# A change to a kernel

A Trainium2 kernel in raw Bass. Each change is traced through the code before it is run; then its result is given, and at the end why.

## The inputs

From the reference program:

~~~python
kernel_name = 'mk_seq_preln_d1_jaxref_r4_e4cb5b'
~~~

The reference program's inputs, by name, type and shape:

~~~text
L0_attn_x: float32 [8, 1024, 256]
L0_attn_ln1_g: float32 [256]
L0_attn_ln1_b: float32 [256]
L0_attn_ln2_g: float32 [256]
L0_attn_ln2_b: float32 [256]
L0_attn_Wr: float32 [256, 256]
L0_attn_Ww: float32 [256, 256]
L0_attn_Wk: float32 [256, 256]
L0_attn_Wv: float32 [256, 256]
L0_attn_Wo: float32 [256, 256]
L0_attn_time_decay: float32 [256]
L0_attn_time_first: float32 [256]
L0_attn_Wkey: float32 [1024, 256]
L0_attn_Wval: float32 [256, 1024]
L0_attn_Wrec: float32 [256, 256]
L0_ffn_expert_sel: float32 [32, 256]
L0_ffn_keys: float32 [32, 256, 128]
L0_ffn_values: float32 [32, 128, 256]
~~~

## The kernel

This version passes the check below. Parts that the changes do not touch are left out, as marked.

~~~python
from contextlib import ExitStack
import numpy as np
import concourse.bass as bass
from concourse import mybir
F32 = mybir.dt.float32
F32R = mybir.dt.float32r
BF16 = mybir.dt.bfloat16
U32 = mybir.dt.uint32
I32 = mybir.dt.int32
ALU = mybir.AluOpType
ACT = mybir.ActivationFunctionType
AX_X = mybir.AxisListType.X
P = 128
LN_EPS = 1e-5
WKV_EPS = 1e-8
B, S, D, F = 8, 1024, 256, 1024
E, DE, TOPK = 32, 128, 4
N = B * S
TILE = 512
NT = N // TILE
J = TILE // P
KD = D // P
KF = F // P
assert S == 2 * TILE and D == 256
ROW = D + TOPK
BLOCK = 256
SUB = BLOCK // P
MAIN = N - TILE
LIST = MAIN + BLOCK
OVERFLOW = E * LIST
EMPTY = OVERFLOW + TOPK * TILE
LIST_ROWS = EMPTY + BLOCK
assert (TOPK + 1) * (MAIN - TILE + 1) > MAIN * TOPK
RING = 8
UNIT = P
EARLY = ((N - TILE) * TOPK - E * (UNIT - 1)) // UNIT // (SUB * RING) * RING
UNITS = -(-((N * TOPK - E) // UNIT + E) // (SUB * RING)) * SUB * RING
NSTEPS = UNITS // SUB
NBLOCKS = UNITS
OUT_ROWS = N * TOPK
W = KD * DE + D
LOADS = 8
ROUND_FIRST = 6
FILLS = 4
FILL_SP = 16
FILL_RINGS = (E - FILL_SP) // FILLS
HEAD = SUB * RING
# ... lines 48 to 54 stand in the diff
PART = E // LOADS
SPACED = 2 * OUT_ROWS
C_IDENT, C_TRI, C_EXPERT, C_LIST, C_OUTROW, C_BLOCK = 0, 128, 256, 288, 320, 336
C_END = C_BLOCK + UNITS
def after(eng, sem, count):
    if isinstance(count, int) and count <= 0:
        return
    eng.wait_ge(sem, count)
def program(nc, x, w_time, w_out, w_rec, w_key, w_val, ln_params, decay_in, sel_in, expert_in,
            consts_in, out, lists, expert_rows, residual):
    with ExitStack() as whole:
        def sem(name):
            return whole.enter_context(nc.semaphore(name))
        def keep(name, shape, dt=F32):
            return whole.enter_context(nc.sbuf_tensor(name, shape, dt))
        consts = keep("consts", [P, C_END])
        gates = keep("gates", [P, N // P, TOPK])
        list_end = keep("list_end", [P, E])
        count = keep("count", [P, E])
        full = keep("full", [P, E])
        zeros = keep("zeros", [P, ROW])
        ones_bf = keep("ones_bf", [P, P], BF16)
        tri_bf = keep("tri_bf", [P, P], BF16)
        ident = consts[:, C_IDENT:C_IDENT + P]
        HALF = E * W * 4
        arena_at = -(-nc.sbuf_base // 32) * 32
        keep("arena", [P, 2, E * W])
        assert nc.sbuf_base == arena_at + 2 * HALF
        values_hi = nc.alloc_sbuf_tensor_at("values_hi", [P, E, D], F32R, offset=arena_at + HALF - E * D * 4)
        experts_lo = nc.alloc_sbuf_tensor_at("experts_lo", [P, E, W], F32R, offset=arena_at + HALF)
        experts_raw = nc.alloc_sbuf_tensor_at("experts_raw", [P, E, W], F32, offset=arena_at + HALF)
        resid = nc.alloc_sbuf_tensor_at("resid", [P, N // P, D], F32, offset=arena_at)
        assert N // P * D * 4 <= HALF
        assert RESID_AHEAD * RESID_PIECE * D * 4 <= HALF - E * D * 4
        resid_loaded = [sem(f"resid_loaded_{h}") for h in ("ahead", "rest")]
        plan_expert = keep("plan_expert", [P, UNITS], I32)
        plan_row = keep("plan_row", [P, UNITS], I32)
        plan_mark = keep("plan_mark", [P, UNITS])
        fill_row = keep("fill_row", [P, E], I32)
        plan_ready, plan_read = sem("plan_ready"), sem("plan_read")
        rows_odd = keep("rows_odd", [P, J, ROW])
        slot = keep("slot", [P, 2, J * TOPK], U32)
        experts_at = nc.sbuf_base
        plan_scratch_at, experts_end = experts_at + LATE_Y * 4, experts_at + EXPERT_WORDS * 4
        experts_split, filled, last_scattered, area_cleared = (
            sem(n) for n in ("experts_split", "filled", "last_scattered", "area_cleared"))
        scattered = [sem(f"scattered_{h}") for h in ("even", "odd")]
        with ExitStack() as mix:
            mixing = mix_phase(nc, mix, sem, locals())
        sent = [sem(f"sent_{r}") for r in range(RING)]
        y_done = sem("y_done")
        with ExitStack() as experts:
            running = expert_phase(nc, experts, sem, locals())
        with ExitStack() as combine:
            summing = combine_phase(nc, combine, sem, locals())
# ... lines 110 to 138 left out
def mix_phase(nc, mix, sem, g):
    x, out = g["x"], g["out"]
    consts, gates, list_end, zeros = g["consts"], g["gates"], g["list_end"], g["zeros"]
    count, full = g["count"], g["full"]
    ones_bf, tri_bf, ident = g["ones_bf"], g["tri_bf"], g["ident"]
    residual, lists = g["residual"], g["lists"]
    values_hi, experts_lo, experts_raw = g["values_hi"], g["experts_lo"], g["experts_raw"]
    plan_ready, resid, resid_loaded = g["plan_ready"], g["resid"], g["resid_loaded"]
# ... lines 147 to 151 left out
    def sb(name, shape, dt=F32):
        return mix.enter_context(nc.sbuf_tensor(name, shape, dt))
    taken = [0, 0]
    def shared(half, name, shape, dt=F32R):
        start = taken[half]
        taken[half] += int(np.prod(shape)) * 4
# ... lines 158 to 185 left out
    loaded = {n: sem(f"loaded_{n}") for n in "consts t k v o r ln decay sel".split()}
    bias_done = sem("bias_done")
    folded = sem("folded")
    split_hi = sem("split_hi")
    split_lo = sem("split_lo")
    split_rest = sem("split_rest")
    setup_v = sem("setup_v")
# ... lines 193 to 210 left out
    rows = [sb("rows_even", [P, J, ROW]), g["rows_odd"]]
# ... lines 212 to 225 left out
    chosen = sb("chosen", [P, J * TOPK, E])
    mask = sb("mask", [P, J, E], BF16)
    place = sb("place", [P, J, E])
    slot_f = sb("slot_f", [P, J * TOPK])
    out_row = sb("out_row", [P, J, TOPK])
    expert = sb("expert", [P, J, TOPK])
# ... lines 232 to 234 left out
    head_first = sb("head_first", [P, HEAD])
    over = ksq[:, 3, 0:J * E].rearrange("p (j e) -> p j e", j=J)
    upto = sb("upto", [P, E])
    PARTS = 2 * E
    REST = UNITS - HEAD
# ... lines 240 to 244 left out
    column = sb("column", [PARTS, 3])
    scratch_at = [g["plan_scratch_at"]]
    def scratch(name, shape, dt=F32):
        start = scratch_at[0]
        scratch_at[0] += int(np.prod(shape)) * (2 if dt == BF16 else 4)
        assert scratch_at[0] <= g["plan_scratch_at"] + LATE_Y * 4
        return nc.alloc_sbuf_tensor_at(name, [P] + shape, dt, offset=start)
    units, units_upto = (bias_columns[:, 0, n * PARTS:(n + 1) * PARTS] for n in range(2))
    offset, full_late = (bias_columns[:, 1, n * PARTS:(n + 1) * PARTS] for n in range(2))
    diag = scratch("plan_diag", [3, PARTS])[0:PARTS]
    passed = scratch("plan_passed", [REST], BF16)[0:PARTS]
    spread = scratch("plan_spread", [2, P], BF16)[0:PARTS]
    pe_, pb, pf, pt, pr = (scratch(f"plan_{n}", [REST]) for n in "expert_of block_of full_of term row_of".split())
    ps = mix.enter_context(nc.psum_tensor("ps", [P, 8, 512], F32))
    TR, PR, VAL, MISC = 0, 2, 4, 6
    PLAN = 6
    LOGITS = slice(2 * J * E, 3 * J * E)
    def per(n):
        return [sem(s) for s in n.split()]
# ... lines 264 to 285 left out
    experts_loaded = [sem(f"experts_loaded_{n}") for n in range(LOADS)]
# ... lines 287 to 313 left out
    def on_sync(sp):
        sp.dma_start(x_sb[:, 0], x[0:TILE, :].rearrange("(j p) d -> p j d", p=P)).then_inc(x_loaded[0], 16)
        for name, to, source in (("decay", decay[:], "decay_in"), ("ln", ln[:], "ln_params"),
                                 ("t", raw_t[:], "w_time"), ("consts", consts[:], "consts_in"),
# ... lines 318 to 350 left out
    def on_tensor(pe):
        def transposes(dst, src, k, ready):
            for j in range(J):
                mm = pe.transpose(ps[:, dst + k, j * P:(j + 1) * P], src[:, j, k * P:(k + 1) * P], ident)
# ... lines 355 to 369 left out
        def step(t, p, pair):
# ... lines 371 to 373 left out
            def second_transposes():
                if has_u:
                    for j in range(J):
                        pe.wait_ge(xn2_ready, J * U + j + 1)
                        for k in range(KD):
                            mm = pe.transpose(ps[:, TR + k, j * P:(j + 1) * P], xn2[:, j, k * P:(k + 1) * P], ident)
                            if j == J - 1:
                                mm.then_inc(t2_ready, 1)
            def branch_transposes():
                if has_v:
# ... lines 384 to 386 left out
                    for j in range(J):
                        for m in range(KD):
                            at = (j % 2) * D + m * P
                            mm = pe.transpose(ps[:, MISC + j // 2, at:at + P], th_c[:, m, j * P:(j + 1) * P], ident)
                    mm.then_inc(cmt_ready, 1)
            if isinstance(t, int) and t == 0:
                pe.wait_ge(loaded["ln"], 16)
                pe.wait_ge(loaded["t"], 16)
                for m in range(8):
                    if m == 5:
                        pe.wait_ge(loaded["consts"], 16)
# ... lines 398 to 559 left out
    def plan_sums(pe):
        pe.wait_ge(plan_counts, 1)
        for n, lhs in enumerate((ones_bf[0:PARTS, :], spread[:, 0, :])):
            pe.matmul(ps[:, PLAN + n, 0:REST], lhs, passed[:], start=True, stop=True)
        pe.matmul(ps[:, PLAN, REST:512], spread[:, 1, :], passed[:, 0:512 - REST], start=True, stop=True)
        pe.matmul(ps[:, PLAN + 1, REST:3 * REST - 512], spread[:, 1, :], passed[:, 512 - REST:REST],
                  start=True, stop=True).then_inc(plan_counts, 1)
    def on_scalar(act):
# ... lines 568 to 571 left out
        def ln_apply(n, dst, src, tile, ready):
            act.wait_ge(rs_ready[n], tile + 1)
            for j in range(J):
                ins = act.activation(dst[:, j, 0:D], src[:, j, :], ACT.Identity, scale=rs[:, n, j:j + 1],
                                     bias=shift_n[:, n, j:j + 1])
            ins.then_inc(ready, 1)
        def step(t, p, pair):
# ... lines 579 to 582 left out
            if isinstance(t, int) and t == 0:
# ... lines 584 to 587 left out
                for k in range(KD):
                    ins = act.activation(wt_hi[:, :, k, :], raw_t[:, :, k, :], ACT.Identity,
                                         scale=ln[:, 0, k:k + 1])
                ins.then_inc(split_hi, 1)
# ... lines 592 to 662 left out
            if has_v:
                landed(act, scattered, p, pair, 4, J * TOPK)
# ... lines 665 to 682 left out
            if has_u:
                for m in range(KD):
# ... lines 685 to 687 left out
                    ins = act.activation(th_c[:, m, :], ps[:, MISC + m, :], ACT.Tanh, scale=0.5,
                                         bias=rec_bias[:, m:m + 1])
                ins.then_inc(thc_ready, 1)
# ... lines 691 to 704 left out
        def round_experts(first, end):
            act.wait_ge(val_ready, NT)
            for n in range(first, end):
                act.wait_ge(experts_loaded[n], 16)
                act.activation(values_hi[:, part(n), :], experts_raw[:, part(n), KD * DE:],
                               ACT.Copy).then_inc(experts_rounded, 1)
        run(act, step)
    over_step = sem("over_step")
    place_summed = sem("place_summed")
    plan = []
    def on_vector(dve):
        def settled(s, n):
            settled_on(dve, s, n)
        def ln_stats(n, src, tile):
            after(dve, rs_ready[n], tile)
            for j in range(J):
                ins = dve.bn_stats(stats[:, n, j, :], src[:, j, :])
            ins.then_inc(stats_ready[n], 1)
        def ln_aggr(n, tile):
            settled(stats_ready[n], tile + 1)
            for j in range(J):
                ins = dve.bn_aggr(mv[:, n, j, :], stats[:, n, j, :])
            ins.then_inc(mv_ready[n], 1)
        def lo1(tile):
            for k in range(KD):
                dve.wait_ge(hi1_ready, 2 * tile + k + 1)
                dve.tensor_tensor(xn1t_lo[:, k, :], ps[:, TR + k, :], xn1t_hi[:, k, :].bitcast(F32),
                                  ALU.subtract).then_inc(xn1t_ready, 1)
        def split(hi, lo, raw, n):
            dve.wait_ge(split_hi, n + 1)
            dve.tensor_tensor(lo[:], raw[:], hi[:].bitcast(F32),
                              ALU.subtract).then_inc(split_lo, 1)
        def split_experts(first, end):
            for n in range(first, end):
                dve.wait_ge(experts_rounded, n + 1)
                dve.tensor_tensor(experts_lo[:, part(n), KD * DE:], experts_raw[:, part(n), KD * DE:],
                                  values_hi[:, part(n), :].bitcast(F32),
                                  ALU.subtract).then_inc(experts_split, 1)
# ... lines 743 to 748 left out
        def step(t, p, pair):
# ... lines 750 to 752 left out
            if isinstance(t, int) and t == 0:
# ... lines 754 to 764 left out
                for k in range(KD):
                    ins = dve.scalar_tensor_tensor(wt_lo[:, :, k, :], raw_t[:, :, k, :], ln[:, 0, k:k + 1],
                                                   wt_hi[:, :, k, :].bitcast(F32), ALU.mult, ALU.subtract)
                ins.then_inc(split_lo, 1)
# ... lines 769 to 773 left out
                dve.wait_ge(loaded["consts"], 16)
                dve.tensor_copy(tri_bf[:], consts[:, C_TRI:C_TRI + P])
                dve.tensor_copy(list_end[:], consts[:, C_LIST:C_LIST + E])
                dve.tensor_copy(out_row[:], consts[:, C_OUTROW:C_OUTROW + J * TOPK]
# ... lines 778 to 781 left out
            def x1_sum():
                dve.wait_ge(xx_ready, V + 1)
                dve.wait_ge(cmt_ready, V + 1)
                for h in range(2):
                    half = xp[:, p, 2 * h:2 * h + 2, :].rearrange("p j d -> p (j d)")
                    ins = dve.tensor_tensor(half, ps[:, MISC + h, :], half, ALU.add)
                ins.then_inc(x1_ready, 1)
# ... lines 789 to 791 left out
            def gated():
                dve.wait_ge(thc_ready, V + 1)
                dve.wait_ge(val_ready, V + 1)
                for m in range(KD):
                    ins = dve.scalar_tensor_tensor(th_c[:, m, :], th_c[:, m, :], 1.0, ps[:, VAL + m, :],
                                                   ALU.add, ALU.mult)
                ins.then_inc(cm_ready, 1)
            if has_v and not closing:
                gated()
            if has_u:
# ... lines 802 to 804 left out
                for j in range(J):
                    ins = dve.scalar_tensor_tensor(
                        xp[:, 1 - p, j, :], xn1[:, 1 - p, j, :], ratio[:, 1 - p, j:j + 1],
                        ps[:, MISC + j // 2, (j % 2) * D:(j % 2 + 1) * D], ALU.mult, ALU.add)
                ins.then_inc(xp_ready, 1)
# ... lines 810 to 817 left out
            if has_t:
                for m in range(KD):
                    dve.wait_ge(u_ready, 2 * t + m + 1)
                    dve.wait_ge(proj_ready, 8 * t + m + 5)
                    dve.tensor_tensor(u[:, m, :], ps[:, PR + m, :], u[:, m, :],
                                      ALU.subtract).then_inc(ku_ready, 1)
            if has_u:
                for k in range(KD):
                    dve.wait_ge(hi2_ready, 2 * U + k + 1)
                    dve.tensor_tensor(xn2t_lo[:, k, :], ps[:, TR + k, :], xn2t_hi[:, k, :].bitcast(F32),
                                      ALU.subtract).then_inc(xn2t_ready, 1)
            if closing:
                x1_sum()
            if has_t:
                for m in range(KD):
                    dve.wait_ge(e_ready, 2 * t + m + 1)
                    dve.wait_ge(proj_ready, 8 * t + m + 7)
                    dve.scalar_tensor_tensor(num[:, m, :], ps[:, VAL + m, :], bias_t[:, 6 + m:7 + m],
                                             den[:, m, :], ALU.add, ALU.mult).then_inc(ev_ready, 1)
# ... lines 837 to 841 left out
            def k_rest(m):
                if has_u:
                    dve.wait_ge(ksq_ready, KF * U + m + 1)
                    dve.wait_ge(khi_ready, KF * U + m + 1)
                    dve.tensor_tensor(k_lo[:, m, :], ksq[:, m % KRING, :], k_hi[:, m, :].bitcast(F32),
                                      ALU.subtract).then_inc(klo_ready, 1)
            def scan(which, buf, m, before, ready):
# ... lines 849 to 853 left out
                dve.tensor_tensor_scan(buf[:, m, :], decay[:, m:m + 1].broadcast_to([P, TILE]),
                                       buf[:, m, :], 0.0 if p == 0 else carry[:, which, m:m + 1],
                                       ALU.mult, ALU.add).then_inc(ready, 1)
# ... lines 857 to 869 left out
            def y_low():
                if has_t:
                    for m in range(KD):
                        dve.wait_ge(yhi_ready, 2 * t + m + 1)
                        dve.tensor_tensor(y_lo[:, m, :], th_r[:, m, :], y_hi[:, m, :].bitcast(F32),
                                          ALU.subtract).then_inc(y_ready, 1)
            def numerators():
                if has_t:
                    dve.wait_ge(num_ready, 2 * t + 2)
                    for m in range(KD):
                        dve.scalar_tensor_tensor(th_r[:, m, :], th_r[:, m, :], 1.0, num[:, m, :],
                                                 ALU.add, ALU.mult).then_inc(thn_ready, 1)
# ... lines 882 to 905 left out
            if isinstance(t, int) and t == 0:
                for raw in (raw_k, raw_r):
                    for k in range(KD):
                        ins = dve.tensor_scalar(raw[:, k, :], raw[:, k, :], ln[:, 2, k:k + 1], None, ALU.mult)
                    ins.then_inc(folded, 1)
# ... lines 911 to 915 left out
        def route(t, p, pair, V):
# ... lines 917 to 921 left out
            for j in range(J):
                ins = dve.max(top8[:, j, :], gate[:, j, :])
            ins.then_inc(route_step, 1)
            settled(route_step, RS * V + 2)
            for j in range(J):
                ins = dve.max_index(top8_at[:, j, :], top8[:, j, :], gate[:, j, :])
            ins.then_inc(route_step, 1)
            dve.tensor_copy(gates[:, bass.ds(V * J, J), :], top8[:, :, 0:TOPK])
            after_route(3)
            dve.tensor_copy(expert[:], top8_at[:, :, 0:TOPK]).then_inc(route_step, 1)
            after_route(4)
            landed(dve, scattered, p, pair, 4, J * TOPK)
            dve.scalar_tensor_tensor(rows[p][:, :, D:ROW], expert[:], float(SPACED), out_row[:],
                                     ALU.mult, ALU.add).then_inc(route_step, 1)
            after_route(5)
            dve.tensor_scalar(out_row[:], out_row[:], float(TILE * TOPK), None, ALU.add)
            after(dve, placed_ready, V)
            dve.tensor_tensor(
                chosen[:].rearrange("p (j k) e -> p j k e", j=J),
                consts[:, C_EXPERT:C_EXPERT + E].unsqueeze(1).unsqueeze(1).broadcast_to([P, J, TOPK, E]),
                expert[:].unsqueeze(3).broadcast_to([P, J, TOPK, E]),
                ALU.is_equal).then_inc(route_step, 1)
            after_route(6)
            with nc.allow_low_precision(reason="counts of 0 and 1 are exact"):
                dve.tensor_reduce(mask[:], chosen[:].rearrange("p (j k) e -> p j e k", j=J), AX_X,
                                  ALU.add).then_inc(mask_ready, 1)
        def route_slots(t, p, pair, V):
            dve.wait_ge(rank_ready, V + 1)
            dve.tensor_tensor(place[:], ps[:, PR, 0:J * E].rearrange("p (j e) -> p j e", j=J),
                              list_end[:].unsqueeze(1).broadcast_to([P, J, E]),
                              ALU.add).then_inc(place_ready, 1)
            dve.wait_ge(place_ready, V + 1)
            dve.tensor_tensor(list_end[:], ps[:, PR, J * E:(J + 1) * E], list_end[:],
                              ALU.add).then_inc(rank_used, 1)
            if isinstance(t, int) and V == NT - 1:
                overflow()
            elif isinstance(V, int) and V >= NT - 3:
                dve.wait_ge(place_ready, V + 1)
                dve.tensor_tensor(chosen[:].rearrange("p (j k) e -> p j k e", j=J),
                                  chosen[:].rearrange("p (j k) e -> p j k e", j=J),
                                  place[:].unsqueeze(2).broadcast_to([P, J, TOPK, E]),
                                  ALU.mult).then_inc(placed_ready, 1)
            dve.wait_ge(placed_ready, V + 1)
            dve.tensor_reduce(slot_f[:], chosen[:], AX_X, ALU.add).then_inc(place_summed, 1)
            dve.wait_ge(place_summed, V + 1)
            landed(dve, scattered, p, pair, 4, J * TOPK)
# ... lines 968 to 970 left out
        def over_chain():
            n = [0]
            def chained(ins):
                n[0] += 1
                ins.then_inc(over_step, 1)
# ... lines 976 to 978 left out
        def overflow_homes():
            first = consts[:, C_LIST:C_LIST + E]
            dve.wait_ge(rank_used, NT - 1)
            dve.tensor_scalar(full_from[:], first, float(MAIN), None, ALU.add)
            chained_over(dve.tensor_tensor(count[:], list_end[:], first, ALU.subtract))
            chained_over(dve.tensor_scalar(full[:], count[:], float(MAIN - TILE), None, ALU.is_gt))
            chained_over(dve.tensor_tensor_scan(full_before[:], zeros[:, 0:E], full[:], 0.0, ALU.add, ALU.add))
            chained_over(dve.tensor_tensor(full_before[:], full_before[:], full[:], ALU.subtract))
            chained_over(dve.tensor_scalar(shift[:], full_before[:], float(TILE), float(OVERFLOW - MAIN),
                                           ALU.mult, ALU.add))
            chained_over(dve.tensor_tensor(shift[:], shift[:], first, ALU.subtract))
# ... lines 990 to 996 left out
            chained_over(dve.tensor_copy(full_late[:, E:PARTS], full[:]))
        def overflow():
            dve.wait_ge(place_ready, NT)
            chained_over(dve.tensor_tensor(over[:], place[:], full_from[:].unsqueeze(1).broadcast_to([P, J, E]),
                                           ALU.is_ge))
            chained_over(dve.tensor_tensor(over[:], over[:], shift[:].unsqueeze(1).broadcast_to([P, J, E]),
                                           ALU.mult))
            dve.tensor_tensor(place[:], place[:], over[:], ALU.add).then_inc(over_done, 1)
            dve.wait_ge(over_done, 1)
            dve.tensor_tensor(chosen[:].rearrange("p (j k) e -> p j k e", j=J),
                              chosen[:].rearrange("p (j k) e -> p j k e", j=J),
                              place[:].unsqueeze(2).broadcast_to([P, J, TOPK, E]),
                              ALU.mult).then_inc(placed_ready, 1)
        def list_ends():
            first = consts[:, C_LIST:C_LIST + E]
            dve.wait_ge(rank_used, NT)
            chained_over(dve.tensor_tensor(count[:], list_end[:], first, ALU.subtract))
            chained_over(dve.tensor_scalar(upto[:], count[:], float(MAIN), None, ALU.min))
            dve.tensor_tensor(fill_row[:], upto[:], first, ALU.add).then_inc(plan_ready, 1)
        n = [0]
        def chained(ins):
            n[0] += 1
            ins.then_inc(plan_step, 1)
            dve.wait_ge(plan_step, n[0])
        def plan_head():
            passing = chosen[:, 0:HEAD, :]
            at = [P, HEAD, E]
            unit = consts[:, C_BLOCK:C_BLOCK + HEAD]
            dve.wait_ge(slot_ready, NT - 1)
            chained(dve.tensor_tensor_scan(upto[:], zeros[:, 0:E], early[:], 0.0, ALU.add, ALU.add))
            chained(dve.tensor_tensor(passing, unit.unsqueeze(2).broadcast_to(at),
                                      upto[:].unsqueeze(1).broadcast_to(at), ALU.is_ge))
            chained(dve.tensor_reduce(slot_f[:], passing, AX_X, ALU.add))
            dve.tensor_copy(plan_expert[:, 0:HEAD], slot_f[:])
            dve.tensor_scalar(plan_mark[:, 0:HEAD], slot_f[:], 1.0, float(SPACED), ALU.add, ALU.mult)
            chained(dve.tensor_tensor(passing, passing, upto[:].unsqueeze(1).broadcast_to(at), ALU.mult))
            chained(dve.tensor_reduce(head_first[:], passing, AX_X, ALU.max))
            dve.tensor_scalar(slot_f[:], slot_f[:], float(LIST), None, ALU.mult)
            chained(dve.tensor_tensor(head_first[:], unit, head_first[:], ALU.subtract))
            chained(dve.scalar_tensor_tensor(plan_row[:, 0:HEAD], head_first[:], float(UNIT), slot_f[:],
                                             ALU.mult, ALU.add))
        def plan_begin(dve):
            dve.wait_ge(plan_ready, LIST_ENDS)
            chained(dve.tensor_scalar(blocks_i[:], count[:], float(UNIT - 1), None, ALU.add))
            chained(dve.tensor_scalar(blocks_i[:], blocks_i[:], UNIT.bit_length() - 1, None,
                                      ALU.logical_shift_right))
            chained(dve.tensor_copy(blocks[:], blocks_i[:]))
            dve.tensor_copy(offset[:, E:PARTS], blocks[:])
            chained(dve.tensor_tensor(units[:, E:PARTS], blocks[:], early[:], ALU.subtract))
            dve.tensor_tensor(offset[:, E - 1:PARTS - 1], offset[:, E - 1:PARTS - 1], early[:], ALU.subtract)
            chained(dve.tensor_tensor_scan(units_upto[:], zeros[:, 0:PARTS], units[:], 0.0, ALU.add, ALU.add))
            for c, row in enumerate((units_upto, offset, full_late)):
                chained(dve.tensor_tensor(diag[:, c, :], row[0:PARTS, :], ident[0:PARTS, 0:PARTS], ALU.mult))
            chained(dve.tensor_reduce(column[:], diag[:], AX_X, ALU.add))
            dve.tensor_scalar(passed[:], consts[0:PARTS, C_BLOCK + HEAD:C_END], column[:, 0:1], None, ALU.is_ge)
            dve.tensor_scalar(spread[:, 0, :], ones_bf[0:PARTS, :], column[:, 1:2], None, ALU.mult)
            dve.tensor_scalar(spread[:, 1, :], ones_bf[0:PARTS, :], column[:, 2:3], None,
                              ALU.mult).then_inc(plan_counts, 1)
        def plan_counted(dve):
            dve.wait_ge(plan_counts, 2)
            dve.tensor_scalar(pt[:], ps[:, PLAN, 0:REST], float(E), -float(E), ALU.is_ge, ALU.mult)
            dve.tensor_tensor(pb[:], consts[:, C_BLOCK + HEAD:C_END], ps[:, PLAN + 1, 0:REST], ALU.subtract)
            dve.tensor_copy(pf[:, 0:512 - REST], ps[:, PLAN, REST:512])
            dve.tensor_copy(pf[:, 512 - REST:REST], ps[:, PLAN + 1, REST:3 * REST - 512]).then_inc(plan_step, 1)
            n[0] += 1
            dve.wait_ge(plan_step, n[0])
            dve.tensor_tensor(pe_[:], pt[:], ps[:, PLAN, 0:REST], ALU.add).then_inc(plan_read, 1)
        def plan_experts(dve):
            dve.wait_ge(plan_read, 1)
            dve.tensor_scalar(plan_mark[:, HEAD:UNITS], pe_[:], 1.0, float(SPACED), ALU.add, ALU.mult)
            dve.tensor_scalar(plan_expert[:, HEAD:UNITS], pe_[:], float(E - 1), None, ALU.min)
            chained(dve.tensor_scalar(pt[:], pe_[:], float(LIST), None, ALU.mult))
            chained(dve.scalar_tensor_tensor(pr[:], pb[:], float(UNIT), pt[:], ALU.mult, ALU.add))
        def plan_rows(dve):
            chained(dve.scalar_tensor_tensor(pt[:], pf[:], float(TILE), pt[:], ALU.mult, ALU.subtract))
            chained(dve.tensor_scalar(pt[:], pt[:], float(OVERFLOW - MAIN), None, ALU.add))
            chained(dve.scalar_tensor_tensor(pt[:], pb[:], float(MAIN // UNIT), pt[:], ALU.is_ge, ALU.mult))
            chained(dve.tensor_tensor(pr[:], pr[:], pt[:], ALU.add))
            chained(dve.tensor_scalar(pt[:], pr[:], -1.0, float(EMPTY), ALU.mult, ALU.add))
            chained(dve.scalar_tensor_tensor(pt[:], pe_[:], float(E), pt[:], ALU.is_ge, ALU.mult))
            dve.tensor_tensor(plan_row[:, HEAD:UNITS], pr[:], pt[:], ALU.add).then_inc(plan_ready, 1)
        run(dve, step)
        plan.extend((split_last, plan_begin, plan_counted, plan_experts, plan_rows))
    def on_gpsimd(pool):
        def ln_scale(n, tile):
            settled_on(pool, mv_ready[n], tile + 1)
            pool.tensor_scalar(ln_a[:, n, :], mv[:, n, :, 1], LN_EPS, 1.0, ALU.add,
                               ALU.mult).then_inc(ln_step[n], 1)
            pool.tensor_scalar(minus_mean[:, n, :], mv[:, n, :, 0], 0.0, -1.0, ALU.add, ALU.mult)
            pool.wait_ge(ln_step[n], LN * tile + 1)
# ... lines 1087 to 1092 left out
        def ln0_scale(tile, q):
            s = ln_step[0]
            settled_on(pool, mv_ready[0], tile + 1)
            pool.tensor_scalar(ln_a[:, 0, :], mv[:, 0, :, 1], LN_EPS, 1.0, ALU.add, ALU.mult).then_inc(s, 1)
            pool.tensor_scalar(minus_mean[:, 0, :], mv[:, 0, :, 0], 0.0, -1.0, ALU.add, ALU.mult)
# ... lines 1098 to 1104 left out
            pool.tensor_scalar(ln_a[:, 0, :], ln_c[:], LN_EPS, 1.0, ALU.add, ALU.mult).then_inc(s, 1)
# ... lines 1106 to 1114 left out
        def split(n, hi, lo, raw):
            pool.wait_ge(split_hi, n + 3)
            pool.tensor_tensor(lo[:], raw[:], hi[:].bitcast(F32), ALU.subtract).then_inc(split_rest, 1)
        def scatter(t, q, first, last):
# ... lines 1119 to 1124 left out
            for n in range(first, last):
                pool.indirect_dma_start(
                    lists, bass.IndirectOffsetOnAxis(ap=slot[:, q, n:n + 1], axis=0),
                    rows[q][:, n // TOPK, :], None).then_inc(
                        last_scattered if isinstance(t, int) and t == NT + 2 else scattered[q], 16)
        def step(t, p, pair):
# ... lines 1131 to 1135 left out
            def places(tile):
                pool.wait_ge(place_ready, tile + 1)
                pool.tensor_tensor(chosen[:].rearrange("p (j k) e -> p j k e", j=J),
                                   chosen[:].rearrange("p (j k) e -> p j k e", j=J),
                                   place[:].unsqueeze(2).broadcast_to([P, J, TOPK, E]),
# ... lines 1141 to 1146 left out
            ahead = 4 if ending else 2
            scatter(t, 1 - p, 0, ahead)
            if has_u:
                pool.wait_ge(xn2_ready, J * (U + 1))
                pool.tensor_tensor(xp[:, 1 - p], xp[:, 1 - p], x_sb[:, 1 - p], ALU.add).then_inc(xx_ready, 1)
            if has_v:
                if not isinstance(V, int) or V > 0:
                    settled_on(pool, x3_ready, V)
                ln_scale(2, V)
            scatter(t, 1 - p, ahead, 6)
            if has_next:
                ln0_scale(t + 1, 1 - p)
            scatter(t, 1 - p, 6, 8)
            if has_t:
                for m in range(KD):
                    pool.wait_ge(thn_ready, 2 * t + m + 1)
                    pool.wait_ge(rden_ready, 2 * t + m + 1)
                    pool.tensor_tensor(th_r[:, m, :], th_r[:, m, :], u[:, m, :],
                                       ALU.mult).then_inc(yprod_ready, 1)
            scatter(t, 1 - p, 8, 16)
            if isinstance(t, int) and t == 0:
                split(0, wk_hi, wk_lo, raw_k)
            if has_v and not opening and not (isinstance(V, int) and V >= NT - 3):
                places(V)
# ... lines 1171 to 1177 stand in the diff
        g[n] for n in ("scattered", "last_scattered", "filled", "area_cleared", "experts_split"))
    fill_row, zeros = g["fill_row"], g["zeros"]
    resid, residual, resid_loaded = g["resid"], g["residual"], g["resid_loaded"]
    def sb(name, shape, dt=F32):
        return scope.enter_context(nc.sbuf_tensor(name, shape, dt))
    def sems(name, n):
        return [sem(f"{name}_{i}") for i in range(n)]
    values_hi, experts_lo, experts_raw = g["values_hi"], g["experts_lo"], g["experts_raw"]
    plan_read, (plan_sums, plan) = g["plan_read"], g["mixing"][5:]
    SLOTS = RING // 2
    K_LAG, H_LAG, Y_LAG = 1, 2, 4
    HBANKS, YBANKS = 2, 2
    assert nc.sbuf_base == g["experts_at"]
    y = sb("y", [P, RING, SUB, D])
    keys = sb("keys", [P, SLOTS, SUB, 2, KD * DE], F32R)
# ... lines 1193 to 1199 stand in the diff
    XT, H, Y = 0, SLOTS, SLOTS + HBANKS
    rows_loaded = sems("rows_loaded", SLOTS)
    sent, y_done = g["sent"], g["y_done"]
    (xt_done, keyhi_ready, keylo_ready, h_done, xhi_ready, x_ready, hhi_ready, h_ready, ycopy_ready, mark_ready,
     dest_ready) = (sem(n) for n in ("xt_done keyhi_ready keylo_ready h_done xhi_ready x_ready hhi_ready "
                                     "h_ready ycopy_ready mark_ready dest_ready").split())
    def loop(eng, step, drain=0):
        with eng.Fori(1, NSTEPS // RING) as ring:
            for r in range(RING):
                step(RING * ring + r, r, ring)
        for i in range(NSTEPS, NSTEPS + drain):
            step(i, i % RING, i // RING)
    def raw_keys(e):
        return experts_raw[:, bass.ds(e, 1), 0:KD * DE].rearrange("p a w -> p (a w)")
    def of_units(eng, table, step, top):
        _, values = nc.values_load_multi_w_load_instructions(
            table[0:1, bass.ds(step * SUB, SUB)], engines=(eng.engine,), min_val=0, max_val=top,
            skip_runtime_bounds_check_because="make_plan writes all of the table, bounded, ahead of plan_ready")
        return values
    def enters(i):
        return not isinstance(i, int) or i < NSTEPS
    def lagging(i, lag):
        return not isinstance(i, int) or lag <= i < NSTEPS + lag
    def settled_on(eng, s, n, also=None):
# ... lines 1224 to 1227 left out
        else:
            with eng.register() as value:
                eng.reg_mov(value, n)
                eng.wait_ge(plan_ready, 1)
# ... lines 1232 to 1239 left out
    def on_sync(sp):
        def step(i, r, ring):
            at = of_units(sp, plan_row, i, LIST_ROWS - UNIT)
            after(sp, x_ready, i - SLOTS + 1)
            for s, row in enumerate(at):
                sp.dma_start(xr[:, r % SLOTS, s, :], lists[bass.ds(row, UNIT), :]
                             ).then_inc(rows_loaded[r % SLOTS], 16)
        sp.wait_ge(plan_ready, LIST_ENDS)
        sp.wait_ge(scattered[0], 16 * NT // 2 * J * TOPK)
        sp.wait_ge(scattered[1], 16 * (NT // 2 - 1) * J * TOPK)
        for i in range(FILL_RINGS * RING):
            if i == RING:
                sp.wait_ge(plan_ready, PLANNED)
# ... lines 1253 to 1258 left out
        sp.wait_ge(last_scattered, 16 * J * TOPK)
# ... lines 1260 to 1267 left out
    def on_tensor(pe):
        def step(i, r, ring):
            if enters(i):
                pe.wait_ge(rows_loaded[r % SLOTS], 16 * SUB * (2 * ring + r // SLOTS + 1))
                for k in range(KD):
                    for s in range(SUB):
                        mm = pe.transpose(ps[:, XT + r % SLOTS, k * BLOCK + s * P:k * BLOCK + (s + 1) * P],
                                          xr[:, r % SLOTS, s, k * P:(k + 1) * P], ident)
                mm.then_inc(xt_done, 1)
            if lagging(i, Y_LAG):
# ... lines 1278 to 1281 left out
                for s, e in enumerate(experts):
                    v_hi = values_hi[:, bass.ds(e, 1), :].rearrange("p a w -> p (a w)")
                    v_lo = experts_lo[:, bass.ds(e, 1), KD * DE:].rearrange("p a w -> p (a w)")
# ... lines 1285 to 1290 left out
            if lagging(i, H_LAG):
# ... lines 1292 to 1295 left out
                for s in range(SUB):
                    c = slice(s * P, (s + 1) * P)
                    n = 0
                    for k in range(KD):
                        for half, m in ((0, xt_hi), (0, xt_lo), (1, xt_hi)):
                            mm = pe.matmul(ps[:, H + q % HBANKS, c],
                                           keys[:, q, s, half, k * DE:(k + 1) * DE],
# ... lines 1303 to 1305 left out
        pe.wait_ge(plan_ready, LIST_ENDS)
# ... lines 1307 to 1313 left out
        pe.wait_ge(plan_ready, PLANNED)
        loop(pe, step, drain=Y_LAG)
    def on_scalar(act):
        ends = []
        def step(i, r, ring):
# ... lines 1319 to 1329 left out
            if lagging(i, Y_LAG):
                b, q = i - Y_LAG, (r - Y_LAG) % RING
                act.wait_ge(y_done, b + 1)
                after(act, sent[q], 16 * SUB * (ring if r >= Y_LAG else ring - 1))
# ... lines 1334 to 1339 left out
            if enters(i):
                q = r % SLOTS
                for s, e in enumerate(experts):
                    ins = act.activation(keys[:, q, s, 0, :], raw_keys(e), ACT.Copy)
                ins.then_inc(keyhi_ready, 1)
            if fills and r % (RING // FILLS) == 1:
                act.dma_start(lists[bass.ds(ends[r // (RING // FILLS)], UNIT), :], zeros[:]).then_inc(filled, 16)
        act.wait_ge(plan_ready, LIST_ENDS)
        for i in range(FILL_RINGS * RING):
            if i == RING:
                act.wait_ge(plan_ready, PLANNED)
            step(i, i % RING, i // RING)
        with act.Fori(FILL_RINGS, NSTEPS // RING) as ring:
            for r in range(RING):
                step(RING * ring + r, r, ring)
        for i in range(NSTEPS, NSTEPS + Y_LAG):
            step(i, i % RING, i // RING)
    def on_vector(dve):
        expert = {}
        def step(i, r, ring):
            if lagging(i, K_LAG):
                b, q = i - K_LAG, (r - K_LAG) % SLOTS
                if r == 0:
                    expert[b % RING if isinstance(b, int) else RING - 1] = of_units(dve, plan_expert, b, E - 1)
                dve.wait_ge(keyhi_ready, b + 1)
                for s, e in enumerate(expert[(r - K_LAG) % RING]):
                    ins = dve.tensor_tensor(keys[:, q, s, 1, :], raw_keys(e), keys[:, q, s, 0, :].bitcast(F32),
                                            ALU.subtract)
                ins.then_inc(keylo_ready, 1)
            if enters(i):
# ... lines 1370 to 1376 stand in the diff
                dve.tensor_tensor(xt_lo[:, q].rearrange("p k b -> p (k b)"), ps[:, XT + q, :],
                                  xt_hi[:, q].rearrange("p k b -> p (k b)").bitcast(F32),
                                  ALU.subtract).then_inc(x_ready, 1)
                if r < RING - 1:
                    expert[r] = of_units(dve, plan_expert, i, E - 1)
            if lagging(i, H_LAG):
                b, q = i - H_LAG, (r - H_LAG) % SLOTS
                dve.wait_ge(hhi_ready, b + 1)
                dve.scalar_tensor_tensor(h_lo[:, q, :], ps[:, H + q % HBANKS, 0:BLOCK], 0.0,
                                         h_hi[:, q, :].bitcast(F32), ALU.max, ALU.subtract
                                         ).then_inc(h_ready, 1)
            if enters(i):
                after(dve, sent[r], 16 * SUB * ring)
                dve.wait_ge(mark_ready, i + 1)
                dve.tensor_reduce(dest[:, r, :], mark[:], AX_X, ALU.min,
# ... lines 1392 to 1398 stand in the diff
                between[i](dve)
        dve.wait_ge(plan_ready, PLANNED)
        loop(dve, step, drain=H_LAG)
    def on_gpsimd(pool):
        def step(i, r, ring):
            settled_on(pool, ycopy_ready, i + 1, dest_ready)
# ... lines 1405 to 1411 stand in the diff
        pool.wait_ge(last_scattered, 16 * J * TOPK)
        for r in range(RING):
            pool.wait_ge(sent[r], 16 * SUB * NSTEPS // RING)
    return on_sync, on_tensor, on_scalar, on_vector, on_gpsimd
def combine_phase(nc, scope, sem, g):
    gates, expert_rows, resid, out = g["gates"], g["expert_rows"], g["resid"], g["out"]
    resid_loaded = g["resid_loaded"]
    GROUPS = 2
    STEPS = N // P // GROUPS
    DEPTH = 8
    ye = scope.enter_context(nc.sbuf_tensor("ye", [P, DEPTH, GROUPS, TOPK, D], F32))
    ye_loaded = [sem(f"ye_loaded_{r}") for r in range(DEPTH)]
    stored = sem("stored")
    sum_step, diag_ready, pair_ready = (sem(n) for n in ("sum_step", "diag_ready", "pair_ready"))
    ident = g["ident"]
    ALONE, PAIR = 2, TOPK - 2
    ADDS = (ALONE + 1) * GROUPS
    DIAGS, BANKS = 4, 8
    diag = nc.alloc_sbuf_tensor_at("gate_diag", [P, DIAGS, GROUPS, PAIR, P], F32, offset=g["arena_at"] + g["HALF"])
    ps = scope.enter_context(nc.psum_tensor("ps3", [P, BANKS, 512], F32))
    assert DEPTH * GROUPS == RESID_PIECE
    sent, y_done = g["sent"], g["y_done"]
    def loop(eng, step):
        for i in range(DEPTH):
# ... lines 1436 to 1439 left out
    def on_sync(sp):
        def step(i, r, ring):
            tokens = GROUPS * P
            after(sp, sum_step, ADDS * (i - DEPTH + 1))
            sp.dma_start(ye[:, r], expert_rows[bass.ds(i * (tokens * TOPK), tokens * TOPK), :]
                         .rearrange("(g p k) d -> p g k d", p=P, k=TOPK)).then_inc(ye_loaded[r], 16)
        for r in range(RING):
            sp.wait_ge(sent[r], 16 * SUB * NSTEPS // RING)
        loop(sp, step)
    def on_vector(dve):
        def step(i, r, ring):
# ... lines 1451 to 1454 left out
            for k in range(ALONE + 1):
                if k == ALONE:
                    dve.wait_ge(pair_ready, i + 1)
                for j in range(GROUPS):
# ... lines 1459 to 1461 left out
                    if k < ALONE:
                        dve.scalar_tensor_tensor(
                            acc, ye[:, r, j, k, :],
                            gates[:, bass.ds(i * GROUPS + j, 1), k:k + 1].rearrange("p a b -> p (a b)"),
                            acc, ALU.mult, ALU.add).then_inc(sum_step, 1)
                    else:
                        dve.tensor_tensor(acc, ps[:, r % BANKS, j * D:(j + 1) * D], acc,
                                          ALU.add).then_inc(sum_step, 1)
# ... lines 1470 to 1481 left out
    def on_scalar(act):
        def diagonals(i, r):
            after(act, pair_ready, i - DIAGS + 1)
            for j in range(GROUPS):
                for n in range(PAIR):
                    ins = act.activation(
                        diag[:, r % DIAGS, j, n, :], ident, ACT.Copy,
                        scale=gates[:, bass.ds(i * GROUPS + j, 1), ALONE + n:ALONE + n + 1]
                        .rearrange("p a b -> p (a b)"))
            ins.then_inc(diag_ready, 1)
        def step(i, r, ring):
            diagonals(i, r)
            if isinstance(i, int) and i == 0:
                return
            store(i - 1, (r - 1) % DEPTH, ring if r else ring - 1)
        def store(i, r, ring):
            act.wait_ge(sum_step, ADDS * (i + 1))
            act.dma_start(out[bass.ds(i * (GROUPS * P), GROUPS * P), :].rearrange("(g p) d -> p g d", p=P),
                          resid[:, bass.ds(i * GROUPS, GROUPS), :]).then_inc(stored, 16)
        act.wait_ge(y_done, NSTEPS)
        loop(act, step)
        store(STEPS - 1, DEPTH - 1, STEPS // DEPTH - 1)
        act.wait_ge(stored, 16 * STEPS)
    return on_sync, on_tensor, on_scalar, on_vector
def kernel(**inputs):
    import concourse.bacc as bacc
    from concourse.bass_utils import run_bass_kernel_spmd
    a = {n.removeprefix("L0_attn_").removeprefix("L0_ffn_"): np.asarray(v) for n, v in inputs.items()}
    def rows_first(w, k):
        return w.T.reshape(k, P, -1).transpose(1, 0, 2)
    consts = np.zeros((P, C_END), np.float32)
    p = np.arange(P)
    consts[:, C_IDENT:C_IDENT + P] = np.eye(P)
    consts[:, C_TRI:C_TRI + P] = p[:, None] < p[None, :]
    consts[:, C_EXPERT:C_EXPERT + E] = np.arange(E)
    consts[:, C_LIST:C_LIST + E] = np.arange(E) * LIST
    consts[:, C_OUTROW:C_OUTROW + J * TOPK] = ((np.arange(J)[None, :, None] * P + p[:, None, None]) * TOPK
                                              + np.arange(TOPK) + SPACED).reshape(P, -1)
    consts[:, C_BLOCK:C_END] = np.arange(NBLOCKS)
    laid = {
        "x": a["x"].reshape(N, D),
        "w_time": np.stack([rows_first(a[n], KD) for n in ("Ww", "Wr", "Wk", "Wv")], axis=1),
        "w_out": rows_first(a["Wo"], KD),
        "w_rec": rows_first(a["Wrec"], KD),
        "w_key": rows_first(a["Wkey"], KD),
        "w_val": rows_first(a["Wval"], KF),
        "ln_params": np.stack([a[n].reshape(KD, P).T for n in ("ln1_g", "ln1_b", "ln2_g", "ln2_b")], axis=1),
        "decay_in": a["time_decay"].reshape(KD, P).T,
        "sel_in": rows_first(a["expert_sel"], KD),
        "expert_in": np.concatenate([a["keys"].reshape(E, KD, P, DE).transpose(2, 0, 1, 3).reshape(P, E, KD * DE),
                                     a["values"].transpose(1, 0, 2)], axis=2),
        "consts_in": consts,
    }
    nc = bacc.Bacc("TRN2", target_bir_lowering=False, num_devices=1)
    arrays, args = {}, {}
    for name, v in laid.items():
        arrays[f"in_{name}"] = np.ascontiguousarray(v)
# ... lines 1539 to 1545 stand in the diff
    return r.results[0]["out_dram"].reshape(B, S, D)
~~~

## The check

Each version is built for the chip and then run in the instruction-level simulator with its race detector on. The run must end, and the outputs must be finite and agree with the reference within bounds. A version can fail by a data race, a semaphore race, a deadlock, NaN or inf, wrong values, a read of memory that it has not written, or a refusal by the build. The simulator fills memory that was never written with NaN and refuses most reads of bytes that still belong to an earlier tile.

## Change 1, to the kernel above

~~~diff
--- before.py
+++ after.py
@@ -48,7 +48,7 @@
 assert FILL_SP == FILLS * FILL_RINGS and HEAD <= EARLY * SUB
 LIST_ENDS, PLANNED = 1, 2
 LATE_Y = RING // 2 * SUB * D
-EXPERT_WORDS = RING * SUB * D + RING // 2 * SUB * (2 * KD * DE + ROW + 2 * KD * P + 2 * P) + SUB * TOPK + RING * SUB
+EXPERT_WORDS = RING * SUB * D + RING // 2 * SUB * (2 * KD * DE + ROW + 2 * KD * P + 2 * P) + 16 + RING * SUB
 RESID_PIECES = 4
 RESID_PIECE = N // P // RESID_PIECES
 RESID_AHEAD = 2
@@ -1171,7 +1171,8 @@
         run(pool, step)
     return on_sync, on_tensor, on_scalar, on_vector, on_gpsimd, plan_sums, plan
 def expert_phase(nc, scope, sem, g):
-    ident, plan_ready = g["ident"], g["plan_ready"]
+    ident, plan_ready, consts = g["ident"], g["plan_ready"], g["consts"]
+    spare_ready = sem("spare_ready")
     plan_expert, plan_row, plan_mark = g["plan_expert"], g["plan_row"], g["plan_mark"]
     lists, expert_rows = g["lists"], g["expert_rows"]
     scattered, last_scattered, filled, area_cleared, experts_split = (
@@ -1193,7 +1194,7 @@
     xr = sb("xr", [P, SLOTS, SUB, ROW])
     xt_hi, xt_lo = (sb(f"xt_{h}", [P, SLOTS, KD, BLOCK], F32R) for h in ("hi", "lo"))
     h_hi, h_lo = (sb(f"h_{h}", [P, SLOTS, BLOCK], F32R) for h in ("hi", "lo"))
-    mark = sb("mark", [P, SUB, TOPK])
+    mark = sb("mark", [P, SUB, TOPK + 1])
     dest = sb("dest", [P, RING, SUB], U32)
     assert nc.sbuf_base <= g["experts_end"]
     ps = scope.enter_context(nc.psum_tensor("ps2", [P, 8, 512], F32))
@@ -1370,7 +1371,7 @@
                 q = r % SLOTS
                 dve.wait_ge(rows_loaded[r % SLOTS], 16 * SUB * (2 * ring + r // SLOTS + 1))
                 after(dve, dest_ready, i)
-                dve.tensor_tensor(mark[:], xr[:, q, :, D:ROW],
+                dve.tensor_tensor(mark[:, :, 0:TOPK], xr[:, q, :, D:ROW],
                                   plan_mark[:, bass.ds(i * SUB, SUB)].unsqueeze(2).broadcast_to([P, SUB, TOPK]),
                                   ALU.subtract).then_inc(mark_ready, 1)
                 dve.wait_ge(xhi_ready, i + 1)
@@ -1392,7 +1393,12 @@
                                   apply_absolute_value=True).then_inc(dest_ready, 1)
         split_last, plan_begin, plan_counted, plan_experts, plan_rows = plan
         between = {0: plan_counted, 1: split_last, 2: plan_experts, 3: plan_rows}
+        for s in range(SUB):
+            ins = dve.tensor_scalar(mark[:, s, TOPK:TOPK + 1], consts[:, C_OUTROW:C_OUTROW + 1], 1.0 / TOPK,
+                                    float(OUT_ROWS - SPACED // TOPK), ALU.mult, ALU.add)
+        ins.then_inc(spare_ready, 1)
         plan_begin(dve)
+        dve.wait_ge(spare_ready, 1)
         for i in range(RING):
             step(i, i, 0)
             if i in between:
@@ -1405,7 +1411,7 @@
             for s in range(SUB):
                 pool.indirect_dma_start(
                     expert_rows, bass.IndirectOffsetOnAxis(ap=dest[:, r, s:s + 1], axis=0), y[:, r, s, :],
-                    None, bounds_check=OUT_ROWS - 1, oob_is_err=False).then_inc(sent[r], 16)
+                    None).then_inc(sent[r], 16)
         for i in range(RING):
             step(i, i, 0)
         loop(pool, step)
@@ -1539,7 +1545,7 @@
         args[name] = nc.dram_tensor(f"in_{name}", v.shape, mybir.dt.from_np(v.dtype), kind="ExternalInput").ap()
     args["out"] = nc.dram_tensor("out_dram", (N, D), F32, kind="ExternalOutput").ap()
     args["lists"] = nc.dram_tensor("lists", (LIST_ROWS, ROW), F32, kind="Internal").ap()
-    args["expert_rows"] = nc.dram_tensor("expert_rows", (N * TOPK, D), F32, kind="Internal").ap()
+    args["expert_rows"] = nc.dram_tensor("expert_rows", (OUT_ROWS + P, D), F32, kind="Internal").ap()
     args["residual"] = nc.dram_tensor("residual", (N, D), F32, kind="Internal").ap()
     program(nc, **args)
     r = run_bass_kernel_spmd(nc, [arrays], core_ids=[0])
~~~

### Trace

1. The diff, in order.
 - `EXPERT_WORDS`: the term `SUB * TOPK` (8 words) becomes 16 words. This moves `experts_end` by 32 bytes.
 - `expert_phase` head: binds `consts` and creates semaphore `spare_ready`.
 - `mark` goes from [P,2,4] to [P,2,5].
 - The subtract into `mark` now writes columns 0:4 only.
 - `on_vector`: two `tensor_scalar` writes into column 4 before `plan_begin`, an increment of `spare_ready`, and a wait after `plan_begin`.
 - `on_gpsimd`: the scatter into `expert_rows` loses `bounds_check=OUT_ROWS - 1, oob_is_err=False`.
 - `expert_rows` grows from 32768 to `OUT_ROWS + P` = 32896 rows.

2. Constants. N=8192, E=32, TOPK=4, P=128, OUT_ROWS=32768, SPACED=65536. UNITS: (32768-32)//128 = 255, plus 32 = 287, rounded up to a multiple of 16 gives 288. NSTEPS = 144, SUB = 2, RING = 8.

3. Space. `y` is 8·2·256 = 4096 words, `keys` 4·2·2·256 = 4096, `xr` 4·2·260 = 2080, the two `xt` together 4096, the two `h` together 2048. These sum to 16416 words = 65664 bytes, so `mark` starts at offset 65664. It needs 2·5·4 = 40 bytes, padded to 64 = 16 words, which is the new term. `dest` is 16 words = 64 bytes. The end is 65792 = EXPERT_WORDS·4, so the assert on `experts_end` holds exactly.
 Kept tensors: arena 131072, consts 2496, gates 1024, three [P,E] 384, zeros 1056 padded, two bf16 tables 512, three plan tables 3456, fill_row 128, rows_odd 4160, slot 128. That sums to 144416 bytes. With 65792 the total is 210208, against about 208 KiB = 212992. The 32 extra bytes fit in the roughly 2,600 left, as far as the printed allocations show.

4. Value of the spare column. `consts[:, C_OUTROW]` for j=0, k=0 is 4p + 65536. Multiplied by 0.25 it is p + 16384; the added constant is 32768 - 16384 = 16384. The result is 32768 + p, exact in fp32. Each partition has its own spare row, 32768 to 32895, all inside 32896 rows.

5. Does the minimum still choose the right row? A real row carries four tags (e_k+1)·65536 + out_row, and `plan_mark` is (e+1)·65536. The matching tag gives 0..32767. Any other differs by at least 65536, so its absolute value is at least 32769. The matching one is below 32768 + p, so the spare never wins for a real row. A zero row gives at least 65536 in all four columns and the spare wins. An empty unit has mark 33·65536 and again the spare wins. Destinations are correct and finite.

6. Is removing the bounds check an out-of-range access? The largest destination is 32768 + 127 = 32895 and the table's last row is 32895. No row goes out of range. The combine phase reads rows `i * (tokens * TOPK)` up to 32767 only, so spare rows never reach the output. Wrong values do not arise here.

7. Who writes column 4 before the first `tensor_reduce`? The two DVE writes do; `ins.then_inc(spare_ready, 1)` sits on the second only, followed by `dve.wait_ge(spare_ready, 1)`. The first write precedes the second on the same in-order engine, with all of `plan_begin` between them and the reduce. The per-step subtract leaves column 4 alone, so the value lasts for all 144 steps. The count of `spare_ready` is 1 once, with a single wait, so no wait is ambiguous or unreachable.

8. Does the early write meet the previous phase? `mark` lies at offset 65664 of a region that the mix scope also uses. Formerly its first write followed `dve.wait_ge(rows_loaded...)`, which hangs behind SP's waits on `plan_ready`, `scattered[0]` and `scattered[1]`. Now the write is issued before `plan_begin`, whose first line is `dve.wait_ge(plan_ready, LIST_ENDS)`, and so without those waits. Which mix buffer holds those bytes depends on allocations left out, so this stays an open hazard and is not counted as a finding.

9. Do scatters now share destination bytes? Formerly padding rows had destinations of at least 65536 and were dropped, so all written rows were unique across the whole kernel. Now every padding row at partition p of every unit writes row 32768 + p. Within one DMA the partitions differ, so indices are unique. Between DMAs they are not.
 At least one unit of the 288 is wholly empty (287 is the maximum used). With 256 units of tokens and about half a unit lost per expert, about 272 are used. About 16 empty units, 8 steps, then stand at the end. Each of those writes all 128 spare rows.

10. What orders these? The pool issues for `s in range(SUB)` two scatters back to back, both `.then_inc(sent[r], 16)`, with no wait between. At a late empty step, s=0 and s=1 both write rows 32768..32895. The next step waits on `ycopy_ready` and `dest_ready`; those say that `y` and `dest` are made, and do not say that the earlier scatter landed. The act engine's `after(act, sent[q], ...)` ties step i only to step i-8. Steps i-7..i and both values of s are thus unordered.
 Does the shared pool queue give an order? The Trainium skill's DMA page says that two DMAs through the same engine are not ordered when they write, and that nothing orders DMAs across the 16 engines; only the completion semaphore does. The suspicion does not close: these are two unordered writes to the same DRAM bytes.

11. Partly filled units add to it earlier. After the 16 head units, an expert's last unit comes about every 8 units, 4 steps apart, inside the 8-step window. Two tails both pad partition 127 nearly always.

12. Could the detector have passed this kernel while blind to indirect destinations? The old scatters, and the fills next to the last scatter, are also unordered but touch disjoint rows, so the passing result fits either exact tracking or none. If none, the version would run through with right numbers, since the bytes are never read.

13. Forecast. Deadlock, bounds, space and values all close. What remains is the write-write overlap on rows 32768..32895 of `expert_rows`, present on every schedule with two padded units in flight, with the early `mark` write as a second possible overlap. A data race is the expected first failure; the residue of doubt is whether the detector sees writes through indirect offsets.

Verdict before the run: it fails with a data race (chance of passing: 33 in 100).

### Result

The version failed with a data race.

~~~text
RaceCondition: Single-core race (core 0)
WRITE(expert_rows) without proper synchronization with prior op WRITE(expert_rows) that updates sent_7 to 448, but this WRITE only waited on sent_7 >= 416. Both are SDMA packets (numbered per (queue, engine) ring, over the whole run, in the order their producers registered them): prior is packet #479 on SWDGE queue 0 (qPoolDynamic) engine 14; current is packet #480 on SWDGE queue 0 (qPoolDynamic) engine 14: same ring (engine 14), but no packet from #479 up to (not including) #480 carries DMB or WB, and a bit on the later packet itself orders nothing before it. Remedy: DMB or WB on the earlier  [cut]
Prior Instruction I-11784 :  PL DMACopy out=[dt.float32@expert_rows_set:[[256, 32896], [1, 256]]] in=[dt.float32@y_set+3840:[[4096, 128], [1, 256]], dt.uint32@dest_set+15:[[16, 128], [1, 1]], R[Pool_last_index_11782]] queue=qPoolDynamic mode=Copy oob_is_err=True cce_op=AluOpType.bypass single_packet=False ant_dge_precooked=False  update:S[sent_7]+=16
Current Instruction I-11690 :  PL DMACopy out=[dt.float32@expert_rows_set:[[256, 32896], [1, 256]]] in=[dt.float32@y_set:[[4096, 128], [1, 256]], dt.uint32@dest_set:[[16, 128], [1, 1]], R[Pool_last_index_11688]] queue=qPoolDynamic mode=Copy oob_is_err=True cce_op=AluOpType.bypass single_packet=False ant_dge_precooked=False  update:S[sent_0]+=16
~~~

## Trying a fix

Steps 9 and 10 found this. `sent_7` at 448 is step 111, s=1; `I-11690` is step 112, s=0, holding only `sent_7 >= 416`, step 103. Both write shared spare rows; same-ring packets #479 and #480 give no write order. The remedy is cut. Rows are needed per ring slot and `s`.

~~~diff
--- before.py
+++ after.py
@@ -1173,5 +1173,4 @@
 def expert_phase(nc, scope, sem, g):
     ident, plan_ready, consts = g["ident"], g["plan_ready"], g["consts"]
-    spare_ready = sem("spare_ready")
     plan_expert, plan_row, plan_mark = g["plan_expert"], g["plan_row"], g["plan_mark"]
     lists, expert_rows = g["lists"], g["expert_rows"]
@@ -1372,4 +1371,7 @@
                 dve.wait_ge(rows_loaded[r % SLOTS], 16 * SUB * (2 * ring + r // SLOTS + 1))
                 after(dve, dest_ready, i)
+                for s in range(SUB):
+                    dve.tensor_scalar(mark[:, s, TOPK:TOPK + 1], consts[:, C_OUTROW:C_OUTROW + 1], 1.0 / TOPK,
+                                      float(OUT_ROWS - SPACED // TOPK + (r * SUB + s) * P), ALU.mult, ALU.add)
                 dve.tensor_tensor(mark[:, :, 0:TOPK], xr[:, q, :, D:ROW],
                                   plan_mark[:, bass.ds(i * SUB, SUB)].unsqueeze(2).broadcast_to([P, SUB, TOPK]),
@@ -1394,10 +1396,5 @@
         split_last, plan_begin, plan_counted, plan_experts, plan_rows = plan
         between = {0: plan_counted, 1: split_last, 2: plan_experts, 3: plan_rows}
-        for s in range(SUB):
-            ins = dve.tensor_scalar(mark[:, s, TOPK:TOPK + 1], consts[:, C_OUTROW:C_OUTROW + 1], 1.0 / TOPK,
-                                    float(OUT_ROWS - SPACED // TOPK), ALU.mult, ALU.add)
-        ins.then_inc(spare_ready, 1)
         plan_begin(dve)
-        dve.wait_ge(spare_ready, 1)
         for i in range(RING):
             step(i, i, 0)
@@ -1546,5 +1543,5 @@
     args["out"] = nc.dram_tensor("out_dram", (N, D), F32, kind="ExternalOutput").ap()
     args["lists"] = nc.dram_tensor("lists", (LIST_ROWS, ROW), F32, kind="Internal").ap()
-    args["expert_rows"] = nc.dram_tensor("expert_rows", (OUT_ROWS + P, D), F32, kind="Internal").ap()
+    args["expert_rows"] = nc.dram_tensor("expert_rows", (OUT_ROWS + RING * SUB * P, D), F32, kind="Internal").ap()
     args["residual"] = nc.dram_tensor("residual", (N, D), F32, kind="Internal").ap()
     program(nc, **args)
~~~

Sixteen spare blocks separate all scatters in flight; a block returns after eight steps, behind `after(dve, sent[r], 16 * SUB * ring)` and its `dest_ready`. Destinations end at 34815, the last row, and stay below 65536, so padding still picks a spare row. Writing column 4 after the `rows_loaded` and `dest_ready` waits also removes step 8's early write; `mark_ready` covers it. SBUF space is unchanged. The residue is a fault the first race hid. Chance of passing: 88 in 100.

The patched version passed the check.

The run confirms that sixteen blocks of spare rows, each reused behind its `sent[r]` wait, remove the race, in the simulator only, as the patched version was not run on a chip. The patch cures the fault and adds no wait. It gives up the one-time write of column 4 for two `tensor_scalar` writes per step, and takes 1920 more rows. The spare value now depends on `r`, and `mark` is one buffer for all steps, so its column has to be rewritten in each step. The early write of step 8 drew no report in the failing version's run, which had executed it long before step 112.

## Why change 1 failed

The deciding rule is on the Trainium skill's DMA page: two DMAs on one queue are not ordered in their writes, and the completion semaphore is what orders them. Before the change, `bounds_check=OUT_ROWS - 1, oob_is_err=False` dropped the padding rows, so scatters in flight together wrote disjoint rows and needed no order.

On a chip (not run) no output should suffer: combine reads rows up to 32767 only, so whichever padding write lands is never read. Only the checker objects.

The trace in hindsight. Steps 9 and 10 decided it.

Step 11 is false: "After the 16 head units, an expert's last unit comes about every 8 units". `units[:, E:PARTS]` = `blocks` − `early` puts each expert's leftover units behind all early ones. EARLY is 104 steps, 208 units, so tails likely cluster after that, one per unit or two (the lines defining `early` are left out). The current scatter's unit 224 is below 256, the least number needed for 32768 rows, so it is not one of step 9's empty units.

Step 12's doubt is settled: the checker sees indirect destinations. Step 8 rested on left-out lines; the patched version writes the spare column after the `rows_loaded` wait, so the question falls away there.

To carry over. When scatter rows that a bounds check used to drop are redirected to a dump area, check that scatters in flight together cannot share a dump row, and that each row's reuse waits on the earlier scatter's completion semaphore.
